# Gated state-space token mixer followed by a top-2 mixture of experts

A Trainium2 kernel in raw Bass, and a series of changes to it. Each change is traced through the code, then its result is given.

The kernel normalises 8192 tokens, with the rows shared out among VectorE, ScalarE and GpSimd, and TensorE transposes them, by way of PSUM, into `xnT` for the expert logits and the mixer. The mixer walks 16 groups of 512 tokens, keeping `xc`, `sz` and `thg` in three rotating slots: TensorE fills PSUM, ScalarE evaluates the table functions, and VectorE runs `chain`, whose seven steps per group each increment `s_ch`. Each token's two experts are chosen, its rows are placed in `moe_in`, and 36 expert tiles are then computed with alternating buffers, their results gathered and added into `out_b` or `xacc`. Constants are built by GpSimd under `s_cst` and `s_con`. Order between engines, and between most dependent instructions of one engine, is made by explicit semaphore counts.

## The inputs

The reference program's inputs, by name, type and shape:

~~~text
L0_attn_x: float32 [32, 256, 128]
L0_attn_W_in: float32 [512, 128]
L0_attn_conv_w: float32 [256, 1, 4]
L0_attn_conv_b: float32 [256]
L0_attn_W_x: float32 [288, 256]
L0_attn_W_dt: float32 [256, 256]
L0_attn_b_dt: float32 [256]
L0_attn_A_log: float32 [256, 16]
L0_attn_D: float32 [256]
L0_attn_W_out: float32 [128, 256]
L0_ffn_w_gate: float32 [128, 8]
L0_ffn_w1: float32 [8, 128, 256]
L0_ffn_w3: float32 [8, 128, 256]
L0_ffn_w2: float32 [8, 256, 128]
~~~

## The kernel

This version passes the check below. Parts that the changes do not touch are left out, as marked.

~~~python
import concourse.bass as bass
from concourse import mybir
from contextlib import ExitStack
F32 = mybir.dt.float32
F32R = mybir.dt.float32r
I32 = mybir.dt.int32
U32 = mybir.dt.uint32
ALU = mybir.AluOpType
ACT = mybir.ActivationFunctionType
AX_X = mybir.AxisListType.X
P = 128
BATCH, SEQ, D = 32, 256, 128
TOKENS = BATCH * SEQ
TILES = TOKENS // P
GROUP = 512
GROUPS = TOKENS // GROUP
GT = GROUP // P
SPG = GROUP // SEQ
INNER, STATE, TAPS = 256, 16, 4
HALVES = INNER // P
EXPERTS, HID, TOP_K = 8, 256, 2
SLOTS = 512
PAIRS = TOKENS * TOP_K
SUB = SLOTS // 2
FULL = PAIRS // SLOTS - 1
MIXED = EXPERTS // 2
MOE_TILES = FULL + MIXED + 1
HALF = MOE_TILES - 1
ENTRIES = FULL + 2 * MIXED + 1
BINS = 2 * EXPERTS
STEPS_T = TOKENS // SUB
NONE = 1000.0
EPS = 1e-5
QUARTERS = 4
FILLED = 16 * 2 * GT
QT = TILES // QUARTERS
OWN, SHARE, HOME = D, D + 2, D + 4
ROW = D + 5
STEPS_A = 12
EXP_CAP = 40.0
SLOT3 = 3
REGION = TOKENS + SLOTS
CHUNKS = ((0, 1), (1, 3))
CHOICES = ((0, 1), (1, 2), (3, 1))
ROWS_V = (13,)
ROWS_P = (1, 3, 5, 6, 9, 11, 14)
ROWS_A = tuple(g for g in range(GROUPS) if g not in ROWS_V + ROWS_P)
BLOCK = 2 * GT
BLOCKS = TILES // BLOCK
STORED = (STEPS_A - 2) // 2
SUMS = ((6, 7), (0, 1, 2, 3, 4, 5))
EARLY = (6, 7)
STORES = (5, 6)
OUTS = 8
CHAIN = 7
TABLES_AT = 78
def block_kernel(nc, x, W_in, conv_w, conv_b, W_x, W_dt, b_dt, A_log, D_skip, W_out,
                 w_gate, w1, w3, w2, out):
    xs_dram = nc.dram_tensor("moe_in", (EXPERTS * REGION, ROW), F32, kind="Internal").ap()
    yt_dram = nc.dram_tensor("moe_out", (PAIRS, D), F32, kind="Internal").ap()
    ctx = ExitStack()
    with ctx:
        def sb(name, shape, dt=F32):
            return ctx.enter_context(nc.sbuf_tensor(name, shape, dt))
        def pb(name):
            return ctx.enter_context(nc.psum_tensor(name, [P, 2 * GROUP], F32))
        def sem(name):
            return ctx.enter_context(nc.semaphore(name))
        xacc = sb("xacc", [P, TILES, D])
        xnT = sb("xnT", [P, TOKENS])
        xn = sb("xn", [P, TILES * ROW])
        xn_row = xn[:, :].rearrange("p (t r) -> p t r", r=ROW)
        WinT = sb("WinT", [P, 2 * INNER])
        Wc = sb("Wc", [P, HALVES, INNER])
        WgB = sb("WgB", [P, 4, P])
        WoT = sb("WoT", [P, HALVES, D])
        cw = sb("cw", [P, HALVES, TAPS])
        cb = sb("cb", [P, HALVES])
        bdt = sb("bdt", [P, HALVES])
        dsk = sb("dsk", [P, HALVES])
        dsk8 = sb("dsk8", [P, HALVES])
        wg = sb("wg", [P, EXPERTS])
        ident = sb("ident", [P, P])
        slot_u = sb("slot_u", [P, TOP_K, TILES], U32)
        eid_i = sb("eid_i", [P, ENTRIES], I32)
        src_i = sb("src_i", [P, ENTRIES], I32)
        dst_u = sb("dst_u", [P, MOE_TILES, GT], U32)
        pad_i = sb("pad_i", [P, EXPERTS], I32)
        nbdt = sb("nbdt", [P, HALVES])
        bdt05 = sb("bdt05", [P, HALVES])
        sf = sb("sf", [P, TOP_K, TILES])
        zrow = sb("zrow", [P, 1, ROW])
        tile_r = sb("tile_r", [P, ENTRIES])
        mine = sb("mine", [P, GT, TOP_K])
        part = sb("part", [P, GT, TOP_K])
        slot_p = sb("slot_p", [P, 2, GT])
        acc = sb("acc", [P, HALVES, GROUP])
        xc = sb("xc", [P, SLOT3, HALVES, GROUP])
        sz = sb("sz", [P, SLOT3, HALVES, GROUP])
        ebuf = sb("ebuf", [P, HALVES, GROUP])
        th = sb("th", [P, HALVES, GROUP])
        al = sb("al", [P, HALVES, GROUP])
        gbuf = sb("gbuf", [P, HALVES, GROUP])
        hbuf = sb("hbuf", [P, HALVES, GROUP])
        Wtap = sb("Wtap", [P, TAPS, P])
        y2 = sb("y2", [P, HALVES, GROUP])
        thg = sb("thg", [P, SLOT3, 2, GROUP])
        whi = sb("whi", [P, 2, 2 * HID], F32R)
        wlo = sb("wlo", [P, 2, 2 * HID], F32R)
        whix = sb("whix", [P, 2 * HID], F32R)
# ... lines 111 to 113 left out
        def in_xn(at, n):
            return xn[:, at:at + n]
# ... lines 116 to 124 left out
        def flat(t):
            return t.rearrange("p a b -> p (a b)")
# ... lines 127 to 131 left out
        tap_raw = sz[:, 0, 0, :].rearrange("p (k d) -> p k d", k=TAPS)
        wo_raw = flat(th[:, :, :])[:, 0:256]
        wdtT = flat(th[:, :, :])[:, 512:1024].rearrange("p (a b) -> p a b", a=2)
        inv16 = th[0:STATE, 0, 256:256 + P]
        ones_pp = flat(al[:, :, :])[:, 0:128]
        tri = flat(al[:, :, :])[:, 128:256]
        iot = flat(al[:, :, :])[:, 256:640].bitcast(I32)
        ones64 = flat(al[:, :, :])[:, 640:704]
        thr = flat(al[:, :, :])[:, 704:704 + STEPS_T]
        skip = flat(al[:, :, :])[:, 736:736 + BINS]
        size = flat(al[:, :, :])[:, 752:752 + BINS]
        cum = flat(al[:, :, :])[:, 768:768 + BINS]
        first = flat(al[:, :, :])[:, 784:785 + BINS]
        pairs = flat(al[:, :, :])[:, 804:804 + EXPERTS]
        cap = flat(al[:, :, :])[:, 816:817]
        rev = flat(al[:, :, :])[:, 832:840]
        tix = flat(al[:, :, :])[:, 840:840 + ENTRIES]
        nte = flat(al[:, :, :])[:, 896:904]
        reg0 = flat(al[:, :, :])[:, 912:920]
        eid_f = flat(al[:, :, :])[:, 920:920 + ENTRIES]
        row_f = flat(al[:, :, :])[:, 960:960 + ENTRIES]
        pad_f = flat(al[:, :, :])[:, 1008:1016]
        st = flat(gbuf[:, :, :])[:, 0:QT * 6].rearrange("p (j s) -> p j s", s=6)
        mv = flat(gbuf[:, :, :])[:, 128:256].rearrange("p (q j s) -> p q j s", q=QUARTERS, s=2)
# ... lines 156 to 161 left out
        def je(t):
            return t.rearrange("p (j e) -> p j e", e=EXPERTS)
        L = je(hbuf[:, 0, :])
# ... lines 165 to 181 left out
        PA, PB, PC, PD = pb("PA"), pb("PB"), pb("PC"), pb("PD")
# ... lines 183 to 187 left out
        s_fill = sem("s_fill")
        s_cst = sem("s_cst")
        s_con = sem("s_con")
        s_tapw = sem("s_tapw")
# ... lines 192 to 209 left out
        s_slot = sem("s_slot")
        s_eid = sem("s_eid")
        s_tab = sem("s_tab")
        s_scat = sem("s_scat")
        s_xr = sem("s_xr")
        s_xp = sem("s_xp")
        s_z = sem("s_z")
        s_tap0 = sem("s_tap0")
        s_taps = sem("s_taps")
        s_cv = sem("s_cv")
        s_xc = sem("s_xc")
        s_sz = sem("s_sz")
        s_u = sem("s_u")
        s_g = sem("s_g")
        s_abs = sem("s_abs")
        s_exp = sem("s_exp")
        s_ln = sem("s_ln")
        s_dt = sem("s_dt")
        s_th = sem("s_th")
        s_al = sem("s_al")
        s_thg = sem("s_thg")
        s_ch = sem("s_ch")
        s_y2 = sem("s_y2")
        s_out = sem("s_out")
        s_add = sem("s_add")
        s_w13 = [sem(f"s_w13_{b}") for b in range(2)]
        s_w2 = [sem(f"s_w2_{b}") for b in range(2)]
        s_xs = [sem(f"s_xs_{b}") for b in range(2)]
        s_ys = [sem(f"s_ys_{b}") for b in range(OUTS)]
        s_w13x = [sem(f"s_w13x_{m}") for m in range(MIXED)]
        s_w2x = [sem(f"s_w2x_{m}") for m in range(MIXED)]
        s_whi = sem("s_whi")
        s_wlo = sem("s_wlo")
        s_whix = sem("s_whix")
        s_wlox = sem("s_wlox")
        s_T = sem("s_T")
        s_xhi = sem("s_xhi")
        s_xlo = sem("s_xlo")
        s_h1 = sem("s_h1")
        s_h3 = sem("s_h3")
        s_sil = sem("s_sil")
# ... lines 251 to 265 left out
        block = ctx.enter_context(nc.Block())
        def mixer(eng, step, first, last):
            def whole(g):
                step(g, g % SLOT3, g + 1 < GROUPS, 0 <= g < GROUPS, 1 <= g <= GROUPS, g >= 2)
            start = max(first, 2)
            for g in range(first, min(start, last)):
                whole(g)
            turns = max(min(last, GROUPS - 1) - start, 0) // SLOT3
            if turns:
                with eng.Fori(0, turns) as i:
                    for k in range(SLOT3):
                        step(i * SLOT3 + (start + k), (start + k) % SLOT3, True, True, True, True)
            for g in range(start + turns * SLOT3, last):
                whole(g)
        def logits_at(q):
            return (q + 1) % 2 * 512 + q // 2 * 256
        def rows_v(quarters):
            return sum(g < quarters * QT // GT for g in ROWS_V)
        def rows_a(quarters):
            return sum(g < quarters * QT // GT for g in ROWS_A)
        def rows_p(quarters):
            return sum(g < quarters * QT // GT for g in ROWS_P)
        def choices(n):
            return sum(q0 < CHUNKS[n][0] + CHUNKS[n][1] for q0, _ in CHOICES)
        def rows_at(t, n):
            if isinstance(t, int):
                return sum(32 if FULL <= u < HALF else 16 for u in range(t % 2, t + 1, 2))
            return n * 16 + 16
        def slots(t):
            return SUB if isinstance(t, int) and t == HALF else SLOTS
        def halves(ap, t):
            n = slots(t)
            return ap if n == SLOTS else ap.rearrange("p (c s) -> p c s", c=HALVES)[:, :, 0:n]
        def is_mixed(t):
            return isinstance(t, int) and FULL <= t < HALF
# ... lines 301 to 320 left out
            def entry(table, t, last):
                at = slice(t, t + 1) if isinstance(t, int) else bass.ds(t, 1)
                return sp.value_load(table[0:1, at], min_val=0, max_val=last)
            def load_weights(t, b):
                e = entry(eid_i, t, EXPERTS - 1)
                sp.wait_ge(s_whi, t - 1)
                sp.wait_ge(s_wlo, t - 1)
                dst = w13[b].rearrange("p (a h) -> p a h", a=2)
                sp.dma_start(dst[:, 0, :], w1[bass.ds(e, 1)].rearrange("e d h -> d (e h)")).then_inc(s_w13[b], 16)
                sp.dma_start(dst[:, 1, :], w3[bass.ds(e, 1)].rearrange("e d h -> d (e h)")).then_inc(s_w13[b], 16)
            def load_rows(t, b):
                row = entry(src_i, t, EXPERTS * REGION - SLOTS)
                sp.wait_ge(s_T, t - 1)
                sp.wait_ge(s_part, t - 1)
                sp.wait_ge(s_dst, t - 1)
                sp.dma_start(xs[b],
                             xs_dram[bass.ds(row, SLOTS), :].rearrange("(j p) d -> p j d", p=P)).then_inc(s_xs[b], 16)
# ... lines 338 to 356 left out
            def load_down_last(t, b, e):
                sp.wait_ge(s_y, t - 1)
                sp.dma_start(w2b[b].rearrange("p (o k d) -> p o k d", o=1, k=HALVES),
                             w2[bass.ds(e, 1)].rearrange("e (k p) d -> p e k d", p=P)).then_inc(s_w2[b], 16)
            def load_down(t, b):
                e = entry(eid_i, t, EXPERTS - 1)
                sp.wait_ge(s_y, t - 1)
                sp.dma_start(w2b[b].rearrange("p (o k d) -> p o k d", o=1, k=HALVES),
                             w2[bass.ds(e, 1)].rearrange("e (k p) d -> p e k d", p=P)).then_inc(s_w2[b], 16)
# ... lines 366 to 372 left out
            def store_base(k):
                sp.wait_ge(s_add, 2 * k + 3)
                at = slice(k * BLOCK, (k + 1) * BLOCK)
                sp.dma_start(out_t[:, at], xacc[:, at]).then_inc(s_base, 16)
# ... lines 377 to 407 left out
            load_down(t + 1, (t + 1) % 2)
            for t in range(t + 2, MOE_TILES):
                if t + 1 < MOE_TILES:
                    held[t + 1] = load_up_last(t + 1, (t + 1) % 2)
                load_down_last(t, t % 2, held[t])
            for k in STORES:
                sp.wait_ge(s_got[k], 16 * TOP_K)
                sp.wait_ge(s_add, 2 * k + 3)
                at = slice(k * BLOCK, (k + 1) * BLOCK)
                sp.dma_start(out_t[:, at], xacc[:, at]).then_inc(s_store, 16)
            last = ((TILES - BLOCK, GT), (TILES - GT, 2), (TILES - 2, 2))
            sp.wait_ge(s_got[BLOCKS - 1], 16 * TOP_K)
            for n, (j, jn) in enumerate(last):
                sp.wait_ge(s_add, GROUPS + n)
                sp.dma_start(out_t[:, j:j + jn], xacc[:, j:j + jn]).then_inc(s_store, 16)
            sp.wait_ge(s_store, 16 * (len(STORES) + len(last)))
        @block.gpsimd
        def _(gp):
            gp.memset(ident[:, :], 0.0).then_inc(s_cst, 1)
            gp.memset(tri, 0.0).then_inc(s_cst, 1)
            gp.memset(ones_pp, 1.0).then_inc(s_cst, 1)
            gp.memset(inv16, 1.0 / STATE).then_inc(s_cst, 1)
            gp.memset(ones64, 1.0).then_inc(s_cst, 1)
            gp.iota(iot[:, 0:STEPS_T], [[SUB, STEPS_T]], base=0, channel_multiplier=0).then_inc(s_cst, 1)
            gp.iota(iot[:, 128:128 + EXPERTS], [[-1, EXPERTS]], base=EXPERTS, channel_multiplier=0).then_inc(s_cst, 1)
            gp.iota(iot[:, 256:256 + FULL], [[2, FULL]], base=0, channel_multiplier=0).then_inc(s_cst, 1)
            gp.iota(iot[:, 256 + FULL:256 + ENTRIES], [[1, 2 * MIXED + 1]], base=0, channel_multiplier=0).then_inc(s_cst, 1)
            gp.iota(iot[:, 320:320 + EXPERTS], [[REGION, EXPERTS]], base=0, channel_multiplier=0).then_inc(s_cst, 1)
            gp.iota(iot[:, 136:136 + STORED * BLOCK], [[TOP_K * P * BLOCK, STORED], [P, BLOCK]], base=0,
                    channel_multiplier=1).then_inc(s_cst, 1)
            gp.iota(iot[:, 136 + STORED * BLOCK:136 + TILES], [[TOP_K * P * BLOCK, BLOCKS - STORED], [1, BLOCK]],
                    base=STORED * TOP_K * P * BLOCK, channel_multiplier=BLOCK).then_inc(s_cst, 1)
            gp.iota(iot[:, 200:201], [[0, 1]], base=PAIRS, channel_multiplier=1).then_inc(s_cst, 1)
            gp.wait_ge(s_cst, 13)
            gp.affine_select(out=ident[:, :], in_=ident[:, :], compare_op=ALU.not_equal, fill=1.0,
                             base=0, pattern=[[-1, P]], channel_multiplier=1).then_inc(s_cst, 1)
            gp.affine_select(out=tri, in_=tri, compare_op=ALU.is_ge, fill=1.0,
                             base=0, pattern=[[-1, P]], channel_multiplier=1).then_inc(s_cst, 1)
            gp.tensor_copy(thr, iot[:, 0:STEPS_T]).then_inc(s_con, 1)
            gp.memset(first[:, BINS:BINS + 1], 0.0).then_inc(s_con, 1)
            gp.tensor_copy(rev, iot[:, 128:128 + EXPERTS]).then_inc(s_con, 1)
            gp.tensor_copy(tix, iot[:, 256:256 + ENTRIES]).then_inc(s_con, 1)
            gp.tensor_copy(reg0, iot[:, 320:320 + EXPERTS]).then_inc(s_con, 1)
            gp.tensor_copy(xn_row[:, :, HOME], iot[:, 136:136 + TILES]).then_inc(s_con, 1)
            gp.memset(zrow[:, :, :], 0.0).then_inc(s_con, 1)
            gp.wait_ge(s_con, 7)
            gp.tensor_copy(zrow[:, 0, HOME:HOME + 1], iot[:, 200:201]).then_inc(s_zrow, 1)
            def normalise(g):
                q = g * GT // QT
                gp.wait_ge(s_shift, q + 1)
                for t in range(g * GT, (g + 1) * GT):
                    at = slice(t - q * QT, t - q * QT + 1)
                    last = gp.tensor_scalar(xn_row[:, t, 0:D], xacc[:, t, :], rstd[:, q, at], shift[:, q, at],
                                            ALU.mult, ALU.add)
                last.then_inc(s_xnp, 1)
# ... lines 463 to 468 left out
            def follow(i):
                if 21 <= i < 32:
                    gp.wait_ge(s_dve, TABLES_AT - 2 + 2 * (i - 21))
                elif 32 <= i < 34:
                    gp.wait_ge(s_cv, 3)
                elif i == 34:
                    gp.wait_ge(s_cv, 4)
                elif i == 35:
                    gp.wait_ge(s_taps, 2)
                elif 36 <= i < 38:
                    gp.wait_ge(s_dt, 1)
                elif i == 38:
                    gp.wait_ge(s_cv, 5)
                elif i >= 39:
                    gp.wait_ge(s_ch, min(1 + (i - 39) * CHAIN // 9, (STEPS_A - 2) * CHAIN))
            for n, (q0, qn) in enumerate(CHUNKS):
                gp.wait_ge(s_slot, n + 1)
# ... lines 486 to 495 left out
            for t in range(MOE_TILES):
                gp.wait_ge(s_dst, t + 1)
                gp.wait_ge(s_yc, t + 1)
                for j in range(slots(t) // P):
                    if j == 1:
                        gp.wait_ge(s_h1, min(t + 3, MOE_TILES))
                    elif j == 2:
                        gp.wait_ge(s_h3, min(t + 3, MOE_TILES))
                    elif j == 3:
                        gp.wait_ge(s_T, min(t + 4, MOE_TILES))
                    gp.indirect_dma_start(yt_dram, bass.IndirectOffsetOnAxis(ap=dst_u[:, t, j:j + 1], axis=0),
                                          yo[t % OUTS][:, j, :], None, bounds_check=PAIRS - 1, oob_is_err=False).then_inc(s_ys[t % OUTS], 16)
# ... lines 508 to 510 left out
            for some in SUMS:
                for c in range(TOP_K):
                    for k in some:
                        if c:
                            gp.wait_ge(s_got[k], 16)
                        elif k >= STORED and k not in EARLY:
                            gp.wait_ge(s_add, 2 * k + 3)
                        dst = out_b[:, k] if k < STORED else xacc[:, k * BLOCK:(k + 1) * BLOCK, :]
# ... lines 519 to 523 left out
        def _(pe):
            def setup(r):
                if r == 0:
# ... lines 527 to 529 left out
                    for kb in range(2):
                        for ob in range(2):
                            at = 512 + kb * 256 + ob * 128
                            last = pe.transpose(PB[:, at:at + P], wdt_raw[:, ob, kb * P:(kb + 1) * P], ident[:, :])
                elif r == 3:
                    pe.wait_ge(s_wcp, 2)
                    pe.wait_ge(s_tapw, TAPS)
                    for k in range(TAPS):
                        last = pe.transpose(PB[:, k * P:(k + 1) * P], tap_raw[:, k, :], ident[:, :])
                elif r == 1:
                    pe.wait_ge(s_wcp, 3)
                    for ib in range(2):
                        pe.transpose(PB[:, ib * P:(ib + 1) * P], wo_raw[:, ib * P:(ib + 1) * P], ident[:, :])
                    for n, rows in enumerate((wxB, wxC)):
                        for ib in range(2):
                            at = 512 + (n * 2 + ib) * P
                            last = pe.matmul(PB[:, at:at + P], rows[:, ib * P:(ib + 1) * P], inv16, start=True, stop=True)
                else:
                    pe.wait_ge(s_wcp, 5)
                    for ib in range(2):
                        for kb in range(2):
                            last = pe.matmul(PB[:, ib * 256:(ib + 1) * 256], wx_raw[:, kb, ib * P:(ib + 1) * P],
                                             wdtT[:, kb, :], start=(kb == 0), stop=(kb == 1))
                last.then_inc(s_wtp, 1)
            pe.wait_ge(s_cst, 15)
            pe.wait_ge(s_wg, 16)
            def logits(g):
                pe.wait_ge(s_xnT, g + 1)
                q = g * GT // QT
                if q >= 2:
                    pe.wait_ge(s_lcp, q - 1)
                for j in range(GT * g, GT * g + GT):
                    at = logits_at(q) + (j - q * QT) * EXPERTS
                    last = pe.matmul(PC[:, at:at + P], xnT[:, j * P:(j + 1) * P],
                                     wg[:, :].unsqueeze(1).broadcast_to([P, P // EXPERTS, EXPERTS]),
                                     start=True, stop=True)
                last.then_inc(s_lg, 1)
            def ranks(n):
                q0, qn = CHUNKS[n]
                pe.wait_ge(s_msk, choices(n))
                m = msk[:, q0 * QT:(q0 + qn) * QT, :].rearrange("p j e -> p (j e)")
                at, to = q0 * QT * EXPERTS, (q0 + qn) * QT * EXPERTS
                pe.matmul(PD[:, at:to], tri, m, start=True, stop=True).then_inc(s_rk, 1)
                pe.matmul(PD[:, 512 + at:512 + to], ones_pp, m, start=True, stop=True).then_inc(s_rk, 1)
            def gates(g, slot, b):
# ... lines 575 to 608 left out
            def source(g, at=0, n=GROUP):
                return xnT[:, bass.ds(g * GROUP + (GROUP + at), n)] if not isinstance(g, int) else \
                    xnT[:, (g + 1) * GROUP + at:(g + 1) * GROUP + at + n]
# ... lines 612 to 618 left out
            def gated(g):
                for c_ in range(HALVES):
                    last = pe.matmul(PB[:, c_ * GROUP:(c_ + 1) * GROUP],
                                     WinT[:, INNER + c_ * P:INNER + (c_ + 1) * P], source(g), start=True, stop=True)
                last.then_inc(s_z, 1)
# ... lines 624 to 645 left out
            def rows(g, between=None):
                if g in ROWS_P:
                    pe.wait_ge(s_xnp, ROWS_P.index(g) + 1)
                elif g in ROWS_V:
                    pe.wait_ge(s_xn, ROWS_V.index(g) + 1)
                else:
# ... lines 652 to 694 left out
            def up(t, b, first):
                pe.wait_ge(s_wlo, t + 1)
                pe.wait_ge(s_xhi, t + 1)
                for m, (ps, free, done) in enumerate(((PA, s_sil, s_h1), (PB, s_hid, s_h3))):
                    if not first:
                        pe.wait_ge(free, t)
                    elif m == 0:
                        pe.wait_ge(s_taps, STEPS_A + 1)
                    else:
# ... lines 704 to 791 left out
        def _(act):
            act.preload_act_table_set("natural_log_exp_and_others")
            def setup(r):
                act.wait_ge(s_wtp, (0, 3, 1, 2).index(r) + 1)
                if r == 0:
                    act.activation(WinT[:, :], PB[:, 0:512], ACT.Copy).then_inc(s_wcp, 1)
                    act.activation(wdtT, PB[:, 512:1024].rearrange("p (a b) -> p a b", a=2), ACT.Copy).then_inc(s_wcp, 1)
                elif r == 3:
                    act.activation(Wtap[:, :, :], PB[:, 0:512].rearrange("p (a b) -> p a b", a=TAPS),
                                   ACT.Copy).then_inc(s_wcp, 1)
                elif r == 1:
                    act.activation(WoT[:, :, :], PB[:, 0:256].rearrange("p (a b) -> p a b", a=2), ACT.Copy,
                                   scale=-0.125).then_inc(s_wcp, 1)
                    act.activation(WgB[:, :, :], PB[:, 512:1024].rearrange("p (a b) -> p a b", a=4),
                                   ACT.Copy).then_inc(s_wcp, 1)
                else:
                    act.activation(Wc[:, :, :], PB[:, 0:512].rearrange("p (a b) -> p a b", a=2),
                                   ACT.Copy).then_inc(s_wcp, 1)
                    act.activation(dsk8[:, :], dsk[:, :], ACT.Copy, scale=-8.0).then_inc(s_wcp, 1)
                    act.activation(nbdt[:, :], bdt[:, :], ACT.Copy, scale=-1.0).then_inc(s_wcp, 1)
                    act.activation(bdt05[:, :], bdt[:, :], ACT.Copy, scale=0.05).then_inc(s_wcp, 1)
            def softmax_exp(n):
                q0, qn = CHUNKS[n]
                J = slice(q0 * QT, (q0 + qn) * QT)
                act.wait_ge(s_dlt, choices(n))
                act.activation(den[:, J], dlt[:, J], ACT.Exp).then_inc(s_edl, 1)
            def normalise(g):
                q = g * GT // QT
                act.wait_ge(s_shift, q + 1)
                for t in range(g * GT, (g + 1) * GT):
                    at = slice(t - q * QT, t - q * QT + 1)
                    last = act.activation(xn_row[:, t, 0:D], xacc[:, t, :], ACT.Identity,
                                          bias=shift[:, q, at], scale=rstd[:, q, at])
                last.then_inc(s_xna, 1)
            def root(q):
                act.wait_ge(s_var, q + 1)
                act.activation(lnv[:, q], var[:, q], ACT.Ln).then_inc(s_lnv, 1)
                act.wait_ge(s_lnv, q + 1)
                act.activation(rst[:, q], lnv[:, q], ACT.Exp, scale=-0.5).then_inc(s_std, 1)
            def take(g):
                act.wait_ge(s_xt, g + 1)
                act.activation(xnT[:, g * GROUP:(g + 1) * GROUP], PA[:, (g % 2) * 512:(g % 2) * 512 + 512],
                               ACT.Copy).then_inc(s_xnT, 1)
            root(0)
            normalise(0)
# ... lines 837 to 865 left out
            act.wait_ge(s_xr, 1)
            act.activation(acc[:, 1, :], PA[:, GROUP:2 * GROUP], ACT.Identity, bias=cb[:, 1:2], scale=cw[:, 1, TAPS - 1:TAPS])
            act.wait_ge(s_xp, 1)
            act.activation(acc[:, 0, SEQ:GROUP], PA[:, SEQ:GROUP], ACT.Identity,
                           bias=cb[:, 0:1], scale=cw[:, 0, TAPS - 1:TAPS]).then_inc(s_tap0, 1)
            setup(1)
            softmax_exp(1)
            act.preload_act_table_set("silu_and_others")
            setup(2)
            act.wait_ge(s_taps, 1)
            act.activation(xc[:, 0, 0, 0:SEQ], PA[:, 0:SEQ], ACT.Silu, bias=cb[:, 0:1])
            act.activation(xc[:, 0].rearrange("p a b -> p (a b)")[:, SEQ:2 * GROUP], flat(acc[:, :, :])[:, SEQ:2 * GROUP],
                           ACT.Silu).then_inc(s_xc, 1)
            act.wait_ge(s_z, 1)
            act.activation(sz[:, 0].rearrange("p a b -> p (a b)"), PB[:, :], ACT.Silu).then_inc(s_sz, 1)
            def mix(g, slot, a, b, c, d, held=False):
                static = isinstance(g, int)
                nxt = (slot + 1) % SLOT3
                def conv():
                    act.wait_ge(s_xr, g + 2)
                    if not (static and g + 1 < 1):
                        act.wait_ge(s_xc, g + 1)
                    act.activation(acc[:, 1, :], PA[:, GROUP:2 * GROUP], ACT.Identity,
                                   bias=cb[:, 1:2], scale=cw[:, 1, TAPS - 1:TAPS])
                    act.wait_ge(s_xp, g + 2)
                    if not (static and g < 2):
                        act.wait_ge(s_ch, g * CHAIN - CHAIN)
                    act.activation(xc[:, nxt, 0, 0:SEQ], PA[:, 0:SEQ], ACT.Silu, bias=cb[:, 0:1])
                    act.activation(acc[:, 0, SEQ:GROUP], PA[:, SEQ:GROUP], ACT.Identity,
                                   bias=cb[:, 0:1], scale=cw[:, 0, TAPS - 1:TAPS]).then_inc(s_tap0, 1)
                def decay():
                    act.wait_ge(s_dt, g)
                    if not (static and g < 2):
                        act.wait_ge(s_ch, g * CHAIN - 2 * CHAIN + 1)
                    for c_ in range(HALVES):
                        last = act.activation(th[:, c_, :], ebuf[:, c_, :], ACT.Tanh, scale=0.05,
                                              bias=bdt05[:, c_:c_ + 1])
                    last.then_inc(s_th, 1)
                    act.wait_ge(s_th, g)
                    if not (static and g < 2):
                        act.wait_ge(s_ch, g * CHAIN - 2 * CHAIN + 5)
                    act.activation(al[:, :, :], th[:, :, :], ACT.Copy, bias=0.5, scale=0.5).then_inc(s_al, 1)
                if c and static and g == STEPS_A:
                    decay()
                if a:
                    conv()
                if c and not (static and g == STEPS_A):
                    decay()
                if b:
                    act.preload_act_table_set("natural_log_exp_and_others")
                    act.wait_ge(s_u, g + 1)
                    if not (static and g < 1):
                        act.wait_ge(s_th, g)
                    for c_ in range(HALVES):
                        last = act.activation(ebuf[:, c_, :], PC[:, c_ * GROUP:(c_ + 1) * GROUP], ACT.Abs,
                                              bias=bdt[:, c_:c_ + 1])
                    last.then_inc(s_abs, 1)
                    act.wait_ge(s_abs, g + 1)
                    act.activation(ebuf[:, :, :], ebuf[:, :, :], ACT.Exp, scale=-1.0).then_inc(s_exp, 1)
                    act.wait_ge(s_exp, g + 1)
                    act.activation(ebuf[:, :, :], ebuf[:, :, :], ACT.Ln, bias=1.0).then_inc(s_ln, 1)
                    act.preload_act_table_set("silu_and_others")
                if a and not held:
                    act.wait_ge(s_z, g + 2)
                    act.activation(sz[:, nxt].rearrange("p a b -> p (a b)"), PB[:, :], ACT.Silu).then_inc(s_sz, 1)
                if b:
                    act.wait_ge(s_g, g + 1)
                    act.activation(thg[:, slot].rearrange("p a b -> p (a b)"), PD[:, :], ACT.Tanh,
                                   scale=0.5).then_inc(s_thg, 1)
                if a and not held:
                    act.wait_ge(s_taps, g + 2)
# ... lines 937 to 941 left out
            def round_w(t, n, b, first):
                act.wait_ge(s_w13[b], n * 32 + 32)
                if not first:
                    act.wait_ge(s_h3, t - 1)
                act.activation(whi[:, b, :], w13[b], ACT.Copy).then_inc(s_whi, 1)
            def round_mixed(t, b):
                m = t - FULL
                act.wait_ge(s_w13x[m], 32)
                if m:
                    act.wait_ge(s_h3, t)
                act.activation(whix[:, :], w13x[m], ACT.Copy).then_inc(s_whix, 1)
            def second(m):
                return act.value_load(eid_i[0:1, FULL + 2 * m + 1:FULL + 2 * m + 2], min_val=0, max_val=EXPERTS - 1)
            def load_second_up(m):
                e = second(m)
                dst = w13x[m].rearrange("p (a h) -> p a h", a=2)
                act.dma_start(dst[:, 0, :], w1[bass.ds(e, 1)].rearrange("e d h -> d (e h)")).then_inc(s_w13x[m], 16)
                act.dma_start(dst[:, 1, :], w3[bass.ds(e, 1)].rearrange("e d h -> d (e h)")).then_inc(s_w13x[m], 16)
            def load_second_down(m):
                e = second(m)
                act.dma_start(w2x[m].rearrange("p (o k d) -> p o k d", o=1, k=HALVES),
                              w2[bass.ds(e, 1)].rearrange("e (k p) d -> p e k d", p=P)).then_inc(s_w2x[m], 16)
            def round_x(t, b):
                act.wait_ge(s_T, t + 1)
                act.activation(xhi[:, b, 0:slots(t)], PD[:, 0:slots(t)], ACT.Copy).then_inc(s_xhi, 1)
            def gate(t, first):
                act.wait_ge(s_h1, t + 1)
                if not first:
                    act.wait_ge(s_hid, t)
                act.activation(halves(sil, t), halves(PA[:, :], t), ACT.Silu).then_inc(s_sil, 1)
# ... lines 972 to 1010 left out
        def _(ve):
            count = [0]
            def link(ins):
                count[0] += 1
                ins.then_inc(s_dve, 1)
                ve.wait_ge(s_dve, count[0])
# ... lines 1017 to 1025 left out
            def variance(q):
                for j in range(QT):
                    last = ve.bn_aggr(mv[:, q, j, :], st[:, j, :])
                link(last)
                ve.tensor_scalar(var[:, q], mv[:, q, :, 1], EPS, None, ALU.add).then_inc(s_var, 1)
                ve.wait_ge(s_var, q + 1)
            def factors(q):
# ... lines 1033 to 1036 left out
                ve.scalar_tensor_tensor(shift[:, q], mv[:, q, :, 0], -1.0, rstd[:, q],
                                        ALU.mult, ALU.mult).then_inc(s_shift, 1)
            def scale(g):
                q = g * GT // QT
                ve.wait_ge(s_shift, q + 1)
# ... lines 1042 to 1053 left out
            def take_logits(q):
                ve.wait_ge(s_lg, (q + 1) * QT // GT)
                at, Q = logits_at(q), slice(q * QT, (q + 1) * QT)
                ve.tensor_copy(L[:, Q, :], je(PC[:, at:at + QT * EXPERTS])).then_inc(s_lcp, 1)
            def chunk(n):
                q0, qn = CHUNKS[n]
                return q0 * QT, qn * QT, slice(q0 * QT, (q0 + qn) * QT)
# ... lines 1061 to 1080 left out
                link(ve.tensor_tensor(tmp[:, J, :], tmp[:, J, :], je(PD[:, 0:512])[:, J, :], ALU.add))
                link(ve.tensor_tensor(tmp[:, J, :], tmp[:, J, :], reg0.unsqueeze(1).broadcast_to(shape), ALU.add))
                for k, oh in enumerate((oh1, oh2)):
                    link(ve.tensor_tensor(L2[:, J, :], oh[:, J, :], tmp[:, J, :], ALU.mult))
                    link(ve.reduce_sum(sf[:, k, J], L2[:, J, :], AX_X))
                ve.wait_ge(s_edl, n + 1)
                link(ve.tensor_scalar(c1[:, J], den[:, J], 1.0, None, ALU.add))
                link(ve.reciprocal(xn_row[:, J, SHARE], c1[:, J]))
                link(ve.tensor_tensor(xn_row[:, J, SHARE + 1], xn_row[:, J, SHARE], den[:, J], ALU.mult))
                ve.tensor_copy(slot_u[:, :, J], sf[:, :, J]).then_inc(s_slot, 1)
            def chain(g, slot, part):
                prv = (slot + 2) % SLOT3
                gates = thg[:, prv]
                def step(ins):
                    ins.then_inc(s_ch, 1)
                def after(n):
                    ve.wait_ge(s_ch, g * CHAIN - CHAIN + n)
                if part == 0:
                    ve.wait_ge(s_th, g)
                    step(ve.scalar_tensor_tensor(gbuf[:, :, :], th[:, :, :], -1.0, xc[:, prv], ALU.add, ALU.mult))
                    ve.wait_ge(s_al, g)
                    step(ve.tensor_scalar(al[:, :, :], al[:, :, :], 0.01, 0.99, ALU.max, ALU.min))
                elif part == 1:
                    after(2)
                    step(ve.memset(al[:, :, :].rearrange("p a (s l) -> p a s l", s=SPG)[:, :, :, 0], 0.0))
                    ve.wait_ge(s_thg, g)
                    step(ve.scalar_tensor_tensor(gbuf[:, :, :], gates[:, 0:1, :].broadcast_to([P, HALVES, GROUP]), 1.0,
                                                 gbuf[:, :, :], ALU.add, ALU.mult))
                elif part == 2:
                    after(4)
                    for c_ in range(HALVES):
                        last = ve.tensor_tensor_scan(hbuf[:, c_, :], al[:, c_, :], gbuf[:, c_, :], 0.0, ALU.mult, ALU.add)
                    step(last)
                elif part == 3:
                    after(5)
                    step(ve.scalar_tensor_tensor(hbuf[:, :, :], gates[:, 1:2, :].broadcast_to([P, HALVES, GROUP]), 1.0,
                                                 hbuf[:, :, :], ALU.add, ALU.mult))
                else:
                    after(6)
                    for c_ in range(HALVES):
                        last = ve.scalar_tensor_tensor(hbuf[:, c_, :], xc[:, prv, c_, :], dsk8[:, c_:c_ + 1],
                                                       hbuf[:, c_, :], ALU.mult, ALU.add)
                    step(last)
                    after(7)
                    ve.wait_ge(s_out, g)
                    if part == 4:
                        ve.tensor_tensor(y2[:, :, :], hbuf[:, :, :], sz[:, prv], ALU.mult).then_inc(s_y2, 1)
                    else:
                        for h in range(2):
                            at = slice(h * SEQ, (h + 1) * SEQ)
                            ve.tensor_tensor(y2[:, :, at], hbuf[:, :, at], sz[:, prv, :, at], ALU.mult).then_inc(s_y2, 1)
            def softplus(g):
                ve.wait_ge(s_ln, g + 1)
                for c_ in range(HALVES):
                    last = ve.scalar_tensor_tensor(ebuf[:, c_, :], PC[:, c_ * GROUP:(c_ + 1) * GROUP],
                                                   nbdt[:, c_:c_ + 1], ebuf[:, c_, :], ALU.max, ALU.add)
                last.then_inc(s_dt, 1)
            def tap(g, j, c_):
                if c_ == 0:
                    if j == 1:
                        ve.wait_ge(s_tap0, g + 2)
                    else:
                        ve.wait_ge(s_cv, g * 2 + j + 1)
                own = slice(1 - c_, SPG)
# ... lines 1145 to 1189 left out
            H = QT // 2
# ... lines 1191 to 1208 left out
            place(0)
            scale(13)
            take_logits(2)
            choose(1)
# ... lines 1213 to 1230 left out
            ve.tensor_scalar(at_t[:, 0:FULL], tix[:, 0:FULL], whole, NONE, ALU.is_ge, ALU.mult)
            link(ve.tensor_scalar(cap, whole, float(2 * FULL), None, ALU.min))
            ve.tensor_tensor(at_t[:, 0:FULL], at_t[:, 0:FULL], tix[:, 0:FULL], ALU.add)
            link(ve.tensor_scalar(at_t[:, FULL:ENTRIES], tix[:, FULL:ENTRIES], cap, None, ALU.add))
# ... lines 1235 to 1247 left out
            link(ve.tensor_copy(src_i[:, :], row_f))
            link(ve.tensor_scalar(eid_f, eid_f, float(EXPERTS - 1), None, ALU.min))
            link(ve.tensor_tensor(pad_f, cnt, reg0, ALU.add))
            link(ve.tensor_copy(pad_i[:, :], pad_f))
# ... lines 1252 to 1259 left out
            def low(t, b, first):
                ve.wait_ge(s_xhi, t + 1)
                if not first:
                    ve.wait_ge(s_h3, t - 1)
                ve.tensor_tensor(xlo[:, b, 0:slots(t)], PD[:, 0:slots(t)], xhi[:, b, 0:slots(t)].bitcast(F32), ALU.subtract).then_inc(s_xlo, 1)
            def glu(t, b, first):
                ve.wait_ge(s_h3, t + 1)
                ve.wait_ge(s_sil, t + 1)
                if not first:
                    ve.wait_ge(s_y, t - 1)
                ve.tensor_tensor(halves(hid[b], t), halves(sil, t), halves(PB[:, :], t), ALU.mult).then_inc(s_hid, 1)
            def low_w(t, b, first):
                ve.wait_ge(s_whi, t + 1)
                if not first:
                    ve.wait_ge(s_h3, t - 1)
                ve.tensor_tensor(wlo[:, b, :], w13[b], whi[:, b, :].bitcast(F32), ALU.subtract).then_inc(s_wlo, 1)
            def tile_at(t):
                return slice(t, t + 1) if isinstance(t, int) else bass.ds(t, 1)
            def low_mixed(t, b):
                ve.wait_ge(s_whix, t - FULL + 1)
                if t > FULL:
                    ve.wait_ge(s_h3, t)
                ve.tensor_tensor(wlox[:, :], w13x[t - FULL], whix[:, :].bitcast(F32), ALU.subtract).then_inc(s_wlox, 1)
            def match(t, n, b, first):
# ... lines 1284 to 1287 left out
                if is_mixed(t):
                    at = FULL + 2 * (t - FULL)
                    for h in range(2):
                        J = slice(h * (GT // 2), (h + 1) * (GT // 2))
# ... lines 1292 to 1301 left out
            def share(t, b, first):
# ... lines 1303 to 1305 left out
                n = slots(t) // P
                ve.tensor_tensor(part[:, 0:n, :], mine[:, 0:n, :], xs[b][:, 0:n, SHARE:SHARE + TOP_K],
                                 ALU.mult).then_inc(s_part, 1)
                ve.scalar_tensor_tensor(dst_u[:, tile_at(t), 0:n], mine[:, 0:n, 1].unsqueeze(1), float(P * BLOCK),
                                        xs[b][:, 0:n, HOME].unsqueeze(1), ALU.mult, ALU.add).then_inc(s_dst, 1)
            def sum_p(t, b, first):
                ve.wait_ge(s_part, t + 1)
                if not first:
                    ve.wait_ge(s_yc, t - 1)
                n = slots(t) // P
                ve.reduce_sum(slot_p[:, b, 0:n], part[:, 0:n, :], AX_X).then_inc(s_ps, 1)
            def scale_y(t, b, ring, used):
                ve.wait_ge(s_y, t + 1)
# ... lines 1319 to 1338 left out
            def static_step_v(t):
                u = t - 1
                tile_step_v(t, t // 2, t % 2, u % OUTS, u // OUTS if u >= OUTS else None, t < 2, t == MOE_TILES - 1)
# ... lines 1342 to 1419 left out
_INS = ['L0_attn_x', 'L0_attn_W_in', 'L0_attn_conv_w', 'L0_attn_conv_b', 'L0_attn_W_x', 'L0_attn_W_dt',
        'L0_attn_b_dt', 'L0_attn_A_log', 'L0_attn_D', 'L0_attn_W_out', 'L0_ffn_w_gate', 'L0_ffn_w1',
        'L0_ffn_w3', 'L0_ffn_w2']
_OUTS = [((BATCH, SEQ, D), 'float32')]
def kernel(**inputs):
# ... lines 1425 to 1430 left out
    for name in _INS:
        a = _np.ascontiguousarray(inputs[name])
        arrays[f"in_{name}_dram"] = a
        args.append(nc.dram_tensor(f"in_{name}_dram", a.shape, _mybir.dt.from_np(a.dtype), kind="ExternalInput").ap())
    for i, (shape, dtype) in enumerate(_OUTS):
        dt = _mybir.dt.from_np(_np.dtype(dtype))
        args.append(nc.dram_tensor(f"out_{i}_dram", shape, dt, kind="ExternalOutput").ap())
# ... lines 1438 to 1441 left out
~~~

## The check

Each version is built for the chip and then run in the instruction-level simulator with its race detector on. The run must end, and the outputs must be finite and agree with the reference within bounds. A version can fail by a data race (a PSUM bank conflict among them), a semaphore race, a deadlock, NaN or inf, wrong values, a read of memory that it has not written, or a refusal by the build. The simulator fills memory that was never written with NaN and refuses most reads of bytes that still belong to an earlier tile.

## Change 1, to the kernel above

~~~diff
--- before.py
+++ after.py
@@ -52,7 +52,8 @@
 EARLY = (6, 7)
 STORES = (5, 6)
 OUTS = 8
-CHAIN = 7
+CHAIN = 6
+SCANNED = 4
 TABLES_AT = 78
 def block_kernel(nc, x, W_in, conv_w, conv_b, W_x, W_dt, b_dt, A_log, D_skip, W_out,
                  w_gate, w1, w3, w2, out):
@@ -87,6 +88,7 @@
         dst_u = sb("dst_u", [P, MOE_TILES, GT], U32)
         pad_i = sb("pad_i", [P, EXPERTS], I32)
         nbdt = sb("nbdt", [P, HALVES])
+        room = sb("room", [P, 1])
         bdt05 = sb("bdt05", [P, HALVES])
         sf = sb("sf", [P, TOP_K, TILES])
         zrow = sb("zrow", [P, 1, ROW])
@@ -227,6 +229,7 @@
         s_dt = sem("s_dt")
         s_th = sem("s_th")
         s_al = sem("s_al")
+        s_room = sem("s_room")
         s_thg = sem("s_thg")
         s_ch = sem("s_ch")
         s_y2 = sem("s_y2")
@@ -425,6 +428,7 @@
         def _(gp):
             gp.memset(ident[:, :], 0.0).then_inc(s_cst, 1)
             gp.memset(tri, 0.0).then_inc(s_cst, 1)
+            gp.memset(room[:, :], 0.99 - 0.5).then_inc(s_cst, 1)
             gp.memset(ones_pp, 1.0).then_inc(s_cst, 1)
             gp.memset(inv16, 1.0 / STATE).then_inc(s_cst, 1)
             gp.memset(ones64, 1.0).then_inc(s_cst, 1)
@@ -438,7 +442,7 @@
             gp.iota(iot[:, 136 + STORED * BLOCK:136 + TILES], [[TOP_K * P * BLOCK, BLOCKS - STORED], [1, BLOCK]],
                     base=STORED * TOP_K * P * BLOCK, channel_multiplier=BLOCK).then_inc(s_cst, 1)
             gp.iota(iot[:, 200:201], [[0, 1]], base=PAIRS, channel_multiplier=1).then_inc(s_cst, 1)
-            gp.wait_ge(s_cst, 13)
+            gp.wait_ge(s_cst, 14)
             gp.affine_select(out=ident[:, :], in_=ident[:, :], compare_op=ALU.not_equal, fill=1.0,
                              base=0, pattern=[[-1, P]], channel_multiplier=1).then_inc(s_cst, 1)
             gp.affine_select(out=tri, in_=tri, compare_op=ALU.is_ge, fill=1.0,
@@ -551,7 +555,7 @@
                             last = pe.matmul(PB[:, ib * 256:(ib + 1) * 256], wx_raw[:, kb, ib * P:(ib + 1) * P],
                                              wdtT[:, kb, :], start=(kb == 0), stop=(kb == 1))
                 last.then_inc(s_wtp, 1)
-            pe.wait_ge(s_cst, 15)
+            pe.wait_ge(s_cst, 16)
             pe.wait_ge(s_wg, 16)
             def logits(g):
                 pe.wait_ge(s_xnT, g + 1)
@@ -903,8 +907,10 @@
                     last.then_inc(s_th, 1)
                     act.wait_ge(s_th, g)
                     if not (static and g < 2):
-                        act.wait_ge(s_ch, g * CHAIN - 2 * CHAIN + 5)
-                    act.activation(al[:, :, :], th[:, :, :], ACT.Copy, bias=0.5, scale=0.5).then_inc(s_al, 1)
+                        act.wait_ge(s_ch, g * CHAIN - 2 * CHAIN + SCANNED)
+                    act.activation(al[:, :, :], th[:, :, :], ACT.Relu, bias=room[:, :], scale=-0.5).then_inc(s_room, 1)
+                    act.wait_ge(s_room, g)
+                    act.activation(al[:, :, :], al[:, :, :], ACT.Copy, bias=0.99, scale=-1.0).then_inc(s_al, 1)
                 if c and static and g == STEPS_A:
                     decay()
                 if a:
@@ -1098,30 +1104,29 @@
                 if part == 0:
                     ve.wait_ge(s_th, g)
                     step(ve.scalar_tensor_tensor(gbuf[:, :, :], th[:, :, :], -1.0, xc[:, prv], ALU.add, ALU.mult))
+                elif part == 1:
+                    after(1)
                     ve.wait_ge(s_al, g)
-                    step(ve.tensor_scalar(al[:, :, :], al[:, :, :], 0.01, 0.99, ALU.max, ALU.min))
-                elif part == 1:
-                    after(2)
                     step(ve.memset(al[:, :, :].rearrange("p a (s l) -> p a s l", s=SPG)[:, :, :, 0], 0.0))
                     ve.wait_ge(s_thg, g)
                     step(ve.scalar_tensor_tensor(gbuf[:, :, :], gates[:, 0:1, :].broadcast_to([P, HALVES, GROUP]), 1.0,
                                                  gbuf[:, :, :], ALU.add, ALU.mult))
                 elif part == 2:
-                    after(4)
+                    after(3)
                     for c_ in range(HALVES):
                         last = ve.tensor_tensor_scan(hbuf[:, c_, :], al[:, c_, :], gbuf[:, c_, :], 0.0, ALU.mult, ALU.add)
                     step(last)
                 elif part == 3:
-                    after(5)
+                    after(4)
                     step(ve.scalar_tensor_tensor(hbuf[:, :, :], gates[:, 1:2, :].broadcast_to([P, HALVES, GROUP]), 1.0,
                                                  hbuf[:, :, :], ALU.add, ALU.mult))
                 else:
-                    after(6)
+                    after(5)
                     for c_ in range(HALVES):
                         last = ve.scalar_tensor_tensor(hbuf[:, c_, :], xc[:, prv, c_, :], dsk8[:, c_:c_ + 1],
                                                        hbuf[:, c_, :], ALU.mult, ALU.add)
                     step(last)
-                    after(7)
+                    after(6)
                     ve.wait_ge(s_out, g)
                     if part == 4:
                         ve.tensor_tensor(y2[:, :, :], hbuf[:, :, :], sz[:, prv], ALU.mult).then_inc(s_y2, 1)
~~~

The upper limit on `al` moves from a VectorE max/min step into two ScalarE activations using the new `room` tile and `s_room`, the 0.01 floor goes, and `s_ch` is renumbered to six steps per group. Two things are to be checked: whether the `room` memset is ordered before `decay` reads it, and whether every `s_ch` wait built on `CHAIN`, `SCANNED` or `after` names the step it needs.

`gp.memset(room[:, :], 0.99 - 0.5)` is one of six memsets, and eight `iota` instructions follow, so fourteen increments precede `gp.wait_ge(s_cst, 14)`. The two `affine_select` instructions make sixteen, which TensorE awaits before any `s_wtp` increment. ScalarE's `setup(1)` and `setup(2)` await `s_wtp` at 3 and 4 and are called ahead of `decay`. The read of `room` is therefore behind its memset.

A group now steps six times: `gbuf`, the `al` memset, first gate, scan, second gate, `dsk8` term. `after(n)` awaits 6(g-1)+n, exactly step n of that group, and each call names the producer it needs; the memset also has `ve.wait_ge(s_al, g)`. `decay` awaits 6(g-2)+1, the step that read `th`, then 6(g-2)+4, the scan that read `al`. `conv` awaits 6(g-1), all of the preceding chain, whose sixth step last reads that `xc` slot. GpSimd's `follow` scales its counts by `CHAIN`, so each still falls in the chain of the same group.

`act.wait_ge(s_room, g)` orders the two activations. They give min(0.5 + 0.5·`th`, 0.99), and `th` is the tanh of a scaled softplus, negative at most by rounding, so the 0.01 floor never applied.

Verdict: it passes the check.

Result: the version passed the check.

## Change 2, on top of change 1

~~~diff
--- before.py
+++ after.py
@@ -555,7 +555,7 @@
                             last = pe.matmul(PB[:, ib * 256:(ib + 1) * 256], wx_raw[:, kb, ib * P:(ib + 1) * P],
                                              wdtT[:, kb, :], start=(kb == 0), stop=(kb == 1))
                 last.then_inc(s_wtp, 1)
-            pe.wait_ge(s_cst, 16)
+            pe.wait_ge(s_cst, 15)
             pe.wait_ge(s_wg, 16)
             def logits(g):
                 pe.wait_ge(s_xnT, g + 1)
~~~

TensorE's opening wait on `s_cst` is lowered from 16 to 15, while GpSimd still makes sixteen increments on it. Two things are to be checked: whether the `affine_select` into `ident` is complete before the first `pe.transpose` reads it, and whether the `affine_select` into `tri` is ordered, by this wait or another semaphore, before the matmul in `ranks` reads it.

GpSimd makes fourteen increments of `s_cst`, waits for all of them, then issues the `affine_select` into `ident` as the fifteenth and the one into `tri` as the sixteenth. The Trainium skill's page "GPSIMD Engine Reference" states that a core starts an instruction once it has finished its share of the one before, and that an instruction completes only when all eight cores are done. Increments therefore arrive in issue order, and a count of 15 means that `ident` is finished. The transposes take `ident`, not `tri`.

`tri` is read by `pe.matmul(PD[:, at:to], tri, m, start=True, stop=True)` in `ranks`. `ranks(0)` awaits `s_msk` at `choices(0)` = 1, for a mask over the first quarter, tiles 0 to 15. `take_logits(0)` copies that quarter's logits only at `s_lg` = 4, covering groups 0 to 3.

Group 1 is in `ROWS_P`, so `rows(1)` awaits `s_xnp` = 1. GpSimd's `normalise(1)` makes that increment behind the `tri` select and `gp.wait_ge(s_con, 7)`, in the same in-order stream. `tri` is complete before its matmul.

Verdict: it passes the check.

Result: the version passed the check.

## Change 3, to the kernel above

~~~diff
--- before.py
+++ after.py
@@ -1112,7 +1112,7 @@
                         last = ve.tensor_tensor_scan(hbuf[:, c_, :], al[:, c_, :], gbuf[:, c_, :], 0.0, ALU.mult, ALU.add)
                     step(last)
                 elif part == 3:
-                    after(5)
+                    after(4)
                     step(ve.scalar_tensor_tensor(hbuf[:, :, :], gates[:, 1:2, :].broadcast_to([P, HALVES, GROUP]), 1.0,
                                                  hbuf[:, :, :], ALU.add, ALU.mult))
                 else:
~~~

In part 3 of `chain`, the wait before the multiplication of `hbuf` by the second gate is lowered from the fifth `s_ch` step of the group to the fourth. Two things are to be checked: whether the writes of `tensor_tensor_scan` to `hbuf` are complete before part 3 reads them, and whether the `s_ch` count that `decay` awaits before overwriting `al` still implies a finished scan.

In `chain` the steps of a group are `gbuf` (1), the `al` limits (2), the memset (3), the first gate (4), the scan (5), the second gate (6) and the `dsk8` term (7). Part 2 already awaits `after(4)` before the two `tensor_tensor_scan` instructions, of which only the second increments `s_ch`. Part 3 now awaits the same count, so for g = 1 both stand at 4, and the wait passes with neither scan finished.

Part 3 reads the whole of `hbuf[:, :, :]`, which the scans write half by half. Both sides run on VectorE, but the Trainium skill's page "VectorE: DVE Perf Modes" states that the drain between operations does not make a same-engine read after write safe. No other wait in `chain` stands between them, so the read of `hbuf` has no order after the scan of `c_` = 0 already in the first group.

`decay` awaits 7(g-2)+5 before it overwrites `al`. The `step` calls keep their order, and the scan still supplies the fifth increment, ahead of part 3 in a strict FIFO queue. That place is unharmed; the unordered read of `hbuf` is a data race.

Verdict: it fails with a data race.

Result: the version failed with a data race.

~~~text
RaceCondition: Single-core race (core 0)
READ(hbuf) without proper synchronization with prior op WRITE(hbuf) which is DVE instruction #291, but this READ is only synchronized with DVE instructions through #288.
Prior Instruction I-4322 : DVE TensorScalarPtr wait:S[s_ch]>=4 out=[dt.float32@hbuf_set:[[1024, 128], [1, 512]]] in=[dt.float32@al_set:[[1024, 128], [1, 512]], 0, dt.float32@gbuf_set:[[1024, 128], [1, 512]]] op0=AluOpType.mult reverse0=False op1=AluOpType.add reverse1=False apply_transpose=False is_tensor_scalar_addr=False is_scalar_tensor_tensor=True is_tensor_tensor_scan=True negate_second_output=False 
[cut]
~~~

## Change 4, on top of change 1

~~~diff
--- before.py
+++ after.py
@@ -442,7 +442,7 @@
             gp.iota(iot[:, 136 + STORED * BLOCK:136 + TILES], [[TOP_K * P * BLOCK, BLOCKS - STORED], [1, BLOCK]],
                     base=STORED * TOP_K * P * BLOCK, channel_multiplier=BLOCK).then_inc(s_cst, 1)
             gp.iota(iot[:, 200:201], [[0, 1]], base=PAIRS, channel_multiplier=1).then_inc(s_cst, 1)
-            gp.wait_ge(s_cst, 14)
+            gp.wait_ge(s_cst, 13)
             gp.affine_select(out=ident[:, :], in_=ident[:, :], compare_op=ALU.not_equal, fill=1.0,
                              base=0, pattern=[[-1, P]], channel_multiplier=1).then_inc(s_cst, 1)
             gp.affine_select(out=tri, in_=tri, compare_op=ALU.is_ge, fill=1.0,
~~~

GpSimd's wait on `s_cst` before the two `affine_select` instructions is lowered from 14 to 13, with fourteen increments issued ahead of it. Two things are to be checked: whether the memsets of `ident` and `tri` are complete before the `affine_select` instructions read them, and whether every `iota` into `iot`, column 200 included, is complete before the `tensor_copy` that reads it.

The fourteen increments ahead of the wait come, in order, from the memsets of `ident`, `tri`, `room`, `ones_pp`, `inv16` and `ones64` (1 to 6) and from eight `iota` instructions (7 to 14). By the Trainium skill's page "GPSIMD Engine Reference", each core takes instructions in turn and one completes only when all eight cores are done, so the increments arrive in this order. A count of 13 covers numbers 1 to 13, and `ident` and `tri` are numbers 1 and 2. Both `affine_select` instructions read finished data.

The copies into `thr`, `rev`, `tix` and `reg0` read what numbers 7 to 11 wrote. The copy into `HOME` reads columns 136 to 199, as `TILES` is 64, from numbers 12 and 13. All of these lie within the count of 13.

Only column 200, number 14, falls outside. Its reader is `gp.tensor_copy(zrow[:, 0, HOME:HOME + 1], iot[:, 200:201])`, behind `gp.wait_ge(s_con, 7)`. Exactly seven instructions increment `s_con`, all issued after number 14, so a count of 7 implies that this `iota` is complete.

Verdict: it passes the check.

Result: the version passed the check.
